# A change to a kernel

A Trainium2 kernel in Tile for eight cores. Each change is traced through the code before it is run; then its result is given, and at the end why.

## The inputs

From the reference program:

~~~python
kernel_name = 'mk_xattn_ffn_d1_seqx_r4_c7e211'
~~~

The reference program's inputs, by name, type and shape, before any split over the cores:

~~~text
x: bfloat16 [4, 512, 1024]
ctx_4096: bfloat16 [4, 64, 1024]
L0_xattn_Wq: bfloat16 [1536, 1024]
L0_xattn_Wk: bfloat16 [384, 1024]
L0_xattn_Wv: bfloat16 [384, 1024]
L0_xattn_Wo: bfloat16 [1024, 1536]
L0_ffn_w_gate: bfloat16 [2752, 1024]
L0_ffn_w_up: bfloat16 [2752, 1024]
L0_ffn_w_down: bfloat16 [1024, 2752]
~~~

## The kernel

This version passes the check below.

~~~python
from contextlib import ExitStack
from concourse import mybir, bass
from concourse.masks import make_identity
from concourse.libnrt import PhysicalAddress, get_dma_mask_from_physical, logical_to_physical_core_id
BF = mybir.dt.bfloat16
F32 = mybir.dt.float32
I8 = mybir.dt.int8
ALU = mybir.AluOpType
AF = mybir.ActivationFunctionType
X = mybir.AxisListType.X
POOL = mybir.EngineType.Pool
SCALE = 96.0 ** -0.5
GROUPS = [list(range(8))]
def input_shard_spec():
    eight = ("core_a", "core_b", "hbm")
    return {
        "x": (("core_a", "core_b"), None, None),
        "ctx_4096": (("core_a", "core_b"), None, None),
        "L0_xattn_Wq": ("hbm", None),
        "L0_xattn_Wk": ("hbm", None),
        "L0_xattn_Wv": ("hbm", None),
        "L0_xattn_Wo": (eight, None),
        "L0_ffn_w_gate": (eight, None),
        "L0_ffn_w_up": (eight, None),
        "L0_ffn_w_down": (eight, None),
    }
def kernel(tc, ins, outs):
    nc = tc.nc
    out = outs[0]
    x, ctx = ins["x"], ins["ctx_4096"]
    Wq, Wk, Wv, Wo = (ins["L0_xattn_" + n] for n in ("Wq", "Wk", "Wv", "Wo"))
    Wg, Wu, Wd = (ins["L0_ffn_w_" + n] for n in ("gate", "up", "down"))
    V, S, G, T = nc.vector, nc.scalar, nc.gpsimd, nc.tensor
    es = ExitStack()
    P0 = es.enter_context(tc.sbuf_pool(name="p0", bufs=1))
    idt = P0.tile([128, 128], BF, name="idt")
    make_identity(nc, idt[:])
    half = P0.tile([128, 1], F32, name="half")
    G.memset(half[:], -0.5)
    gu_all = P0.tile([128, 2, 8, 8, 344], BF, name="gu_all")
    x1 = [P0.tile([128, 1024], F32, name="x1_%d" % c) for c in range(2)]
    xqT = [P0.tile([128, 8, 128], BF, name="xqT%d" % c) for c in range(2)]
    sx = [P0.tile([128, 1], F32, name="sx%d" % c) for c in range(2)]
    wsend = [P0.tile([128, 2752], BF, name="ws%d" % i) for i in range(2)]
    dsend = P0.tile([128, 22, 128], BF, name="dsend")
    def layernorm(pool, src, dst):
        st = pool.tile([128, 12], F32, name="bnst", bufs=3)
        mv = pool.tile([128, 4], F32, name="bnmv", bufs=3)
        V.bn_stats(st[:, 0:6], src[:, 0:512])
        V.bn_stats(st[:, 6:12], src[:, 512:1024])
        V.bn_aggr(mv[:, 0:2], st[:])
        V.tensor_scalar(mv[:, 2:3], mv[:, 1:2], 1e-5, None, ALU.add)
        G.tensor_tensor(mv[:, 3:4], mv[:, 2:3], half[:], ALU.pow)
        V.tensor_scalar(dst, src, mv[:, 0:1], mv[:, 3:4], ALU.subtract, ALU.mult)
    def absmax_scale(pool, am, s):
        n = s.shape[0]
        inv = pool.tile([128, 1], F32, name="inv", bufs=4)
        V.tensor_scalar(s, am, 1.0 / 127.0, 1e-8, ALU.mult, ALU.max)
        V.reciprocal(inv[0:n, :], s)
        return inv[0:n, :]
    def copy(eng, dst, src):
        if eng == "s":
            S.copy(dst, src)
        else:
            V.tensor_copy(dst, src)
    ae = ExitStack()
    A = ae.enter_context(tc.sbuf_pool(name="att", bufs=1))
    wo_all = A.tile([128, 8, 12, 128], BF, name="wo_all")
    aorecv = [A.tile([128, 12, 128], BF, name="aorecv%d" % c) for c in range(2)]
    wosend = A.tile([128, 12, 128], BF, name="wosend")
    qT = A.tile([128, 8, 512], BF, name="qT")
    kT = A.tile([128, 2, 576], BF, name="kT")
    v = A.tile([128, 4, 2, 97], BF, name="v")
    vc = A.tile([128, 2, 2, 97], BF, name="vc")
    xo = A.tile([128, 2, 1024], BF, name="xo")
    ee = ExitStack()
    E = ee.enter_context(tc.sbuf_pool(name="early", bufs=1, side="right"))
    PE1 = ee.enter_context(tc.psum_pool(name="ps1", bufs=1))
    pid = nc.sync.partition_id()
    G.memset(v[:, :, :, 96:97], 1.0)
    G.memset(vc[:], 0.0)
    G.memset(vc[0:64, 0, :, 96:97], 1.0)
    G.memset(vc[64:128, 1, :, 96:97], 1.0)
    G.memset(dsend[:, 21, :], 0.0)
    def nat(*parts):
        a = E.tile([128, 1024], BF, name="nat", bufs=8)
        for (r0, n, w, src) in parts:
            nc.sync.dma_start(out=a[r0:r0 + n, 0:w], in_=src)
        return a
    def bank():
        return PE1.tile([128, 512], F32, name="bk", bufs=8)
    def transpose_blocks(mk, src, rows, dst, ncol=8, evict="s"):
        t = mk()[:].bitcast(BF).rearrange("p (k r) -> p k r", k=8)
        for k in range(ncol):
            T.transpose(t[:, k, 0:rows], src[0:rows, k * 128:(k + 1) * 128], idt[0:rows, 0:rows])
        copy(evict, dst, t[:, 0:ncol, 0:rows])
    xnT = E.tile([128, 8, 640], BF, name="xnT")
    wkT = E.tile([128, 8, 192], BF, name="wkT")
    wvT = E.tile([128, 8, 192], BF, name="wvT")
    def xtile(t):
        a = nat((0, 128, 1024, x[0, t * 128:(t + 1) * 128, :]))
        layernorm(E, a, a[:])
        transpose_blocks(bank, a, 128, xnT[:, :, t * 128:(t + 1) * 128], evict="vs"[t % 2])
    def load_kv(W, wT):
        for g in range(2):
            a = nat((0, 96, 1024, W[g * 96:(g + 1) * 96, :]))
            transpose_blocks(bank, a, 96, wT[:, :, g * 96:(g + 1) * 96])
    xtile(0)
    xtile(1)
    cx = nat((0, 64, 1024, ctx[0]), (64, 64, 1024, ctx[0]))
    transpose_blocks(bank, cx, 128, xnT[:, :, 512:640])
    xtile(2)
    load_kv(Wk, wkT)
    xtile(3)
    psc = bank()
    for g in range(2):
        ps = bank()
        lt = [wkT[:, k, g * 96:g * 96 + 96] for k in range(8)]
        for k in range(8):
            T.matmul(ps[0:96, :], lhsT=lt[k], rhs=xnT[:, k, 0:512], start=k == 0, stop=k == 7)
        for k in range(8):
            T.matmul(psc[0:96, g * 64:g * 64 + 64], lhsT=lt[k], rhs=xnT[:, k, 512:576], start=k == 0, stop=k == 7)
        V.tensor_copy(kT[0:96, g, 0:512], ps[0:96, :])
    V.tensor_copy(kT[0:96, :, 512:576], psc[0:96, 0:128].rearrange("p (g n) -> p g n", g=2))
    load_kv(Wv, wvT)
    def q_chunk(g, j):
        r0 = (4 * g + 3) * 96 + 32 * j
        a = nat((0, 96, 1024, Wq[(4 * g + j) * 96:(4 * g + j + 1) * 96, :]), (96, 32, 1024, Wq[r0:r0 + 32, :]))
        wT = E.tile([128, 8, 128], BF, name="wT", bufs=2)
        transpose_blocks(bank, a, 128, wT[:])
        ps = bank()
        for k in range(8):
            T.matmul(ps[:], lhsT=wT[:, k, :], rhs=xnT[:, k, 0:512], start=k == 0, stop=k == 7)
        S.activation(qT[0:96, 4 * g + j, :], ps[0:96, :], AF.Copy, scale=SCALE)
        V.tensor_scalar(qT[32 * j:32 * j + 32, 4 * g + 3, :], ps[96:128, :], SCALE, None, ALU.mult)
    def scales(a, rows, widths):
        am = E.tile([128, 4], F32, name="wam", bufs=4)
        for i, (t, w) in enumerate(zip(a, widths)):
            V.tensor_reduce(out=am[0:rows, i:i + 1], in_=t[0:rows, 0:w], axis=X, op=ALU.max, apply_absolute_value=True)
        if len(a) > 1:
            V.tensor_reduce(out=am[0:rows, 3:4], in_=am[0:rows, 0:len(a)], axis=X, op=ALU.max)
        m = am[0:rows, 3:4] if len(a) > 1 else am[0:rows, 0:1]
        s = am[0:rows, 3:4]
        return s, absmax_scale(E, m, s)
    def requant(a, rows, n, s, inv):
        i8 = E.tile([128, 1024], I8, name="wi8", bufs=1)
        S.activation(i8[0:rows, 0:n], a[0:rows, 0:n], AF.Copy, scale=inv)
        dq = E.tile([128, 1024], BF, name="wdq", bufs=2)
        V.tensor_scalar(dq[0:rows, 0:n], i8[0:rows, 0:n], s, None, ALU.mult)
        return dq
    cc_cm = tc.collective(
        replica_groups=GROUPS,
        shared_outs=[wo_all[:], gu_all[:, 0], gu_all[:, 1], aorecv[0][:], aorecv[1][:]], sems=5)
    cc = cc_cm.__enter__()
    def prep_wo():
        w0 = nat((0, 128, 1024, Wo[:, 0:1024]))
        w1 = nat((0, 128, 512, Wo[:, 1024:1536]))
        transpose_blocks(bank, w0, 128, wosend[:, 0:8, :], evict="v")
        transpose_blocks(bank, w1, 128, wosend[:, 8:12, :], ncol=4)
        i_wo = cc.remote_dma_broadcast_einops(
            wo_all[:].rearrange("p r k o -> p r (k o)"), wosend[:].rearrange("p k o -> p (k o)"),
            remote_sem=cc.sems[0], repeat="R p f -> S p R f")
        cc.wait_inc(cc.sems[0], i_wo, acquire=[wo_all[:]])
    def prep_gu(wi, W, t):
        snd = wsend[wi][:].rearrange("p (k r) -> p k r", k=8)
        rows = 128 if t < 2 else 88
        a = nat((0, rows, 1024, W[t * 128:t * 128 + rows, :]))
        s, inv = scales([a], rows, [1024])
        dq = requant(a, rows, 1024, s, inv)
        transpose_blocks(bank, dq, rows, snd[:, :, t * 128:t * 128 + rows], evict="sv"[t % 2])
        if t == 2:
            inc = cc.remote_dma_broadcast_einops(
                gu_all[:, wi].rearrange("p r k o -> p r (k o)"), wsend[wi][:],
                remote_sem=cc.sems[1 + wi], repeat="R p f -> S p R f")
            cc.wait_inc(cc.sems[1 + wi], inc, acquire=[gu_all[:, wi]])
    for t in range(5):
        ps = bank()
        for k in range(8):
            T.matmul(ps[:, 0:192], lhsT=xnT[:, k, t * 128:(t + 1) * 128], rhs=wvT[:, k, :], start=k == 0, stop=k == 7)
        pv = ps[:, 0:192].rearrange("p (g d) -> p g d", g=2)
        if t < 4:
            S.copy(v[:, t, :, 0:96], pv)
        else:
            S.copy(vc[0:64, 0, :, 0:96], pv[0:64])
            S.copy(vc[64:128, 1, :, 0:96], pv[64:128])
    for j in range(3):
        q_chunk(0, j)
        prep_gu(0, Wg, j)
    for j in range(3):
        q_chunk(1, j)
        prep_gu(1, Wu, j)
    prep_wo()
    for c in range(2):
        nc.sync.dma_start(out=xo[:, c, :], in_=x[0, bass.ds((pid % 2) * 128 + c * 256, 128), :])
    dn = [nat((0, 128, w, Wd[:, c0:c0 + w])) for (c0, w) in ((0, 1024), (1024, 1024), (2048, 704))]
    s, inv = scales(dn, 128, (1024, 1024, 704))
    for i, w in enumerate((1024, 1024, 704)):
        dq = requant(dn[i], 128, w, s, inv)
        t = bank()[:].bitcast(BF).rearrange("p (k r) -> p k r", k=8)
        nb = w // 128
        for k in range(nb):
            T.transpose(t[:, k, :], dq[:, k * 128:(k + 1) * 128], idt[:])
        copy("sv"[i % 2], dsend[:, 8 * i:8 * i + nb, :], t[:, 0:nb, :])
        if i == 2:
            T.transpose(t[0:64, nb, :], dq[:, 640:704], idt[:])
            S.copy(dsend[0:64, 21, :], t[0:64, nb, :])
    ee.close()
    le = ExitStack()
    L = le.enter_context(tc.sbuf_pool(name="late", bufs=1, side="right", reuse_waits="tile"))
    PS = le.enter_context(tc.psum_pool(name="ps2", bufs=1, reuse_waits="tile"))
    aosend = [L.tile([128, 2, 6, 128], BF, name="aosend%d" % c) for c in range(2)]
    pairs = [(q, g, hp) for q in range(4) for g in range(2) for hp in range(2)]
    sc, at, atT, pvt, osb = {}, {}, {}, {}, {}
    def scores(i):
        q, g, hp = pairs[i]
        ps = sc[i] = PS.tile([128, 1536], F32, name="sc", bufs=2)
        nm = L.tile([128, 2], F32, name="nm", bufs=4)
        a = at[i] = L.tile([128, 1152], BF, name="at", bufs=3)
        lt = [qT[0:96, 4 * g + 2 * hp + e, q * 128:(q + 1) * 128] for e in range(2)]
        T.matmul(ps[:, 0:512], lhsT=lt[0], rhs=kT[0:96, g, 0:512], start=True, stop=True)
        T.matmul(ps[:, 512:576], lhsT=lt[0], rhs=kT[0:96, g, 512:576], start=True, stop=True)
        T.matmul(ps[:, 960:1024], lhsT=lt[1], rhs=kT[0:96, g, 512:576], start=True, stop=True)
        T.matmul(ps[:, 1024:1536], lhsT=lt[1], rhs=kT[0:96, g, 0:512], start=True, stop=True)
        for e in range(2):
            win = ps[:, 0:576] if e == 0 else ps[:, 960:1536]
            V.tensor_reduce(out=nm[:, e:e + 1], in_=win, axis=X, op=ALU.max, negate=True)
            S.activation(a[:, e * 576:(e + 1) * 576], win, AF.Exp, bias=nm[:, e:e + 1])
    def trans(i, gi=None):
        a = at[i] if i < n else None
        spare = sc[min(i, n - 1)][:].bitcast(BF)
        cx = spare[:, 1152:1280]
        ob = spare[:, 1280:1664]
        if a:
            mm = PS.tile([128, 8, 128], BF, name="mm", bufs=1)
            o = atT[i] = L.tile([128, 9, 128], BF, name="atT", bufs=2)
            T.transpose(cx, a[:, 512:640], idt[:])
            for b in range(8):
                T.transpose(mm[:, b, :], a[:, (b + b // 4) * 128:(b + b // 4 + 1) * 128], idt[:])
        if gi is not None:
            for j in range(3):
                T.transpose(ob[:, j * 128:(j + 1) * 128], osb[gi][:, j * 128:(j + 1) * 128], idt[:])
        if a:
            V.tensor_copy(o[:, 0:5, :], mm[:, 0:5, :])
            S.copy(o[:, 5:8, :], mm[:, 5:8, :])
            S.copy(o[:, 8, :], cx)
        if gi is not None:
            q, g, _ = pairs[2 * gi]
            S.copy(aosend[q // 2][:, q % 2, 3 * g:3 * g + 3, :], ob.rearrange("p (j t) -> p j t", j=3))
    def pvs(i):
        q, g, hp = pairs[i]
        if hp == 0:
            pvt[i // 2] = PS.tile([128, 512], F32, name="pv", bufs=1)
        p = pvt[i // 2]
        for e in range(2):
            o = p[:, (2 * hp + e) * 97:(2 * hp + e + 1) * 97]
            for b in range(4):
                T.matmul(o, lhsT=atT[i][:, 4 * e + b, :], rhs=v[:, b, g, :], start=b == 0, stop=False)
            T.matmul(o, lhsT=atT[i][:, 8, :], rhs=vc[:, e, g, :], start=False, stop=True)
        if hp == 1:
            o4 = p[:, 0:388].rearrange("p (h d) -> p h d", h=4)
            rc = L.tile([128, 4, 1], F32, name="rc", bufs=2)
            V.reciprocal(rc[:], o4[:, :, 96:97])
            ob = osb[i // 2] = L.tile([128, 384], BF, name="osb", bufs=2)
            V.tensor_tensor(ob[:].rearrange("p (h d) -> p h d", h=4), o4[:, :, 0:96], rc[:].to_broadcast([128, 4, 96]), ALU.mult)
    def exchange(c):
        for arm in tc.SwitchCoreId([POOL], n=256):
            r = arm.logical % 8
            h = r % 2
            for tgt, par in ((r ^ 1, 1 - h), (r, h)):
                phys = logical_to_physical_core_id(arm.logical - r + tgt, arm.node_id_4, trn_type="TRN2")
                pa = PhysicalAddress.from_phys(phys, node_id=arm.node_id_4)
                cc.remote_dma(aorecv[c][:, 6 * h:6 * h + 6, :], aosend[c][:, par], remote_sem=cc.sems[3 + c],
                              pid=pa.pnc, routing_id=pa.rid,
                              dma_engine_mask=get_dma_mask_from_physical(arm.pa.phys, phys))
        cc.wait_inc(cc.sems[3 + c], 32, acquire=[aorecv[c][:]])
    def wo_proj(c):
        ps = PS.tile([128, 1536], F32, name="sc", bufs=2)
        for hf in range(2):
            hs = slice(hf * 512, (hf + 1) * 512)
            for kk in range(12):
                T.matmul(ps[:, hs], lhsT=aorecv[c][:, kk, :], rhs=wo_all[:, 4 * hf:4 * hf + 4, kk, :],
                         start=kk == 0, stop=kk == 11)
            V.tensor_tensor(x1[c][:, hs], ps[:, hs], xo[:, c, hs], ALU.add)
    xq = {}
    def ln2(c):
        xc = L.tile([128, 1024], F32, name="xc", bufs=1)
        layernorm(L, x1[c], xc[:])
        am = L.tile([128, 1], F32, name="xam", bufs=2)
        V.tensor_reduce(out=am[:], in_=xc[:], axis=X, op=ALU.max, apply_absolute_value=True)
        inv = absmax_scale(L, am[:], sx[c][:])
        i8 = L.tile([128, 1024], I8, name="xi8", bufs=1)
        S.activation(i8[:], xc[:], AF.Copy, scale=inv)
        xq[c] = L.tile([128, 1024], BF, name="xq", bufs=2)
        V.tensor_copy(xq[c][:], i8[:])
    def xq_trans(c):
        mk = lambda: PS.tile([128, 512], F32, name="mm", bufs=1)
        transpose_blocks(mk, xq[c], 128, xqT[c][:], evict="v")
    n = len(pairs)
    with tc.manual_schedule(engines={mybir.EngineType.PE}):
        scores(0)
        for i in range(n + 2):
            if i + 1 < n:
                scores(i + 1)
            gi = (i - 3) // 2 if i >= 3 and i % 2 == 1 else None
            trans(i, gi)
            if gi is not None and gi % 4 == 3:
                exchange(gi // 4)
            if 1 <= i <= n:
                pvs(i - 1)
        wo_proj(0)
        ln2(0)
        wo_proj(1)
        ln2(1)
        xq_trans(0)
        xq_trans(1)
    cc_cm.__exit__(None, None, None)
    le.close()
    ae.close()
    F = es.enter_context(tc.sbuf_pool(name="ffn", bufs=1, reuse_waits="tile"))
    PF = es.enter_context(tc.psum_pool(name="ps3", bufs=1, reuse_waits="tile"))
    down_all = F.tile([128, 8, 22, 128], BF, name="down_all")
    with tc.collective(replica_groups=GROUPS, shared_outs=[down_all[:]], sems=1) as c2:
        inc = c2.remote_dma_broadcast_einops(
            down_all[:].rearrange("p r k o -> p r (k o)"), dsend[:].rearrange("p k o -> p (k o)"),
            remote_sem=c2.sems[0], repeat="R p f -> S p R f")
        c2.wait_inc(c2.sems[0], inc, acquire=[down_all[:]])
    hq = {}
    def gate_up(c):
        h = F.tile([128, 2752], F32, name="h", bufs=2)
        hm = F.tile([128, 8], F32, name="hm", bufs=2)
        for R in range(8):
            ps = PF.tile([128, 1024], F32, name="gu", bufs=3)
            for wi in range(2):
                for k in range(8):
                    T.matmul(ps[:, wi * 512:wi * 512 + 344], lhsT=xqT[c][:, k, :], rhs=gu_all[:, wi, R, k, :],
                             start=k == 0, stop=k == 7)
            sil = F.tile([128, 344], F32, name="sil", bufs=2)
            S.activation(sil[:], ps[:, 0:344], AF.Silu, scale=sx[c][:])
            hs = h[:, R * 344:(R + 1) * 344]
            V.scalar_tensor_tensor(hs, ps[:, 512:856], sx[c][:], sil[:], ALU.mult, ALU.mult)
            V.tensor_reduce(out=hm[:, R:R + 1], in_=hs, axis=X, op=ALU.max, apply_absolute_value=True)
        am = F.tile([128, 1], F32, name="ham", bufs=2)
        sh = F.tile([128, 1], F32, name="sh", bufs=2)
        V.tensor_reduce(out=am[:], in_=hm[:], axis=X, op=ALU.max)
        inv = absmax_scale(F, am[:], sh[:])
        q = F.tile([128, 2816], BF, name="hq", bufs=1)
        G.memset(q[:, 2752:2816], 0.0)
        for (c0, w) in ((0, 1024), (1024, 1024), (2048, 704)):
            i8 = F.tile([128, 1024], I8, name="hi8", bufs=2)
            S.activation(i8[:, 0:w], h[:, c0:c0 + w], AF.Copy, scale=inv)
            V.tensor_copy(q[:, c0:c0 + w], i8[:, 0:w])
        hq[c] = (q, sh)
    def down(c, w, done):
        q, sh = hq[c]
        hqT = F.tile([128, 22, 128], BF, name="hqT", bufs=2)
        mk = lambda: PF.tile([128, 512], F32, name="mm", bufs=2)
        for i, (c0, nb) in enumerate(((0, 8), (8, 8), (16, 6))):
            transpose_blocks(mk, q[:, c0 * 128:(c0 + nb) * 128], 128, hqT[:, c0:c0 + nb, :], ncol=nb, evict="vsv"[i])
        y = F.tile([128, 1024], BF, name="y", bufs=2)
        for p in range(1024 // w):
            hs = slice(p * w, (p + 1) * w)
            ps = PF.tile([128, 512], F32, name="gu", bufs=3)
            for k in range(22):
                T.matmul(ps[:, 0:w], lhsT=hqT[:, k, :], rhs=down_all[:, p * w // 128:(p + 1) * w // 128, k, :],
                         start=k == 0, stop=k == 21)
            V.scalar_tensor_tensor(y[:, hs], ps[:, 0:w], sh[:], x1[c][:, hs], ALU.mult, ALU.add)
            done(y, hs)
    gate_up(0)
    gate_up(1)
    fin = gu_all[:].rearrange("p a r k o -> p (a r k o)")[:, 0:16384].rearrange("p (c r d) -> p c r d", c=2, r=8)
    with tc.collective(replica_groups=GROUPS, shared_outs=[fin], sems=6) as c3:
        def send(c, sem):
            def f(y, hs):
                sm = sem.pop(0)
                for arm in tc.SwitchCoreId([POOL], n=256):
                    r = arm.logical % 8
                    phys = logical_to_physical_core_id(arm.logical - r, arm.node_id_4, trn_type="TRN2")
                    pa = PhysicalAddress.from_phys(phys, node_id=arm.node_id_4)
                    full = get_dma_mask_from_physical(arm.pa.phys, phys)
                    bits = [e for e in range(16) if full >> e & 1][:8]
                    c3.remote_dma(fin[:, c, r, hs], y[:, hs], remote_sem=sm, pid=pa.pnc, routing_id=pa.rid,
                                  dma_engine_mask=sum(1 << e for e in bits))
                    if r == 0:
                        c3.wait_inc(sm, 64, acquire=[fin[:, c, :, hs]])
                for r in range(8):
                    t0 = (2 * c + r % 2) * 128
                    [nc.sync, nc.scalar][r % 2].dma_start(out=out[r // 2, t0:t0 + 128, hs], in_=fin[:, c, r, hs])
            return f
        down(0, 512, send(0, list(c3.sems[0:2])))
        down(1, 256, send(1, list(c3.sems[2:6])))
    es.close()
~~~

## The check

Each version is built for the chip and then run in the instruction-level simulator with its race detector on. The run must end, and the outputs must be finite and agree with the reference within bounds. A version can fail by a data race, a semaphore race, a deadlock, NaN or inf, wrong values, a read of memory that it has not written, or a refusal by the build. The simulator fills memory that was never written with NaN and refuses most reads of bytes that still belong to an earlier tile. Tile gives a tile its slot at its first write; tiles of one tag take their slots in the order in which the code first writes them, while other ready work may be reordered; a deadlock over slots is found when the kernel is built.

## Change 1, to the kernel above

~~~diff
--- before.py
+++ after.py
@@ -37,7 +37,7 @@
     make_identity(nc, idt[:])
     half = P0.tile([128, 1], F32, name="half")
     G.memset(half[:], -0.5)
-    gu_all = P0.tile([128, 2, 8, 8, 344], BF, name="gu_all")
+    gu_all = [P0.tile([128, 8, 8, 344], BF, name="gu_all%d" % i) for i in range(2)]
     x1 = [P0.tile([128, 1024], F32, name="x1_%d" % c) for c in range(2)]
     xqT = [P0.tile([128, 8, 128], BF, name="xqT%d" % c) for c in range(2)]
     sx = [P0.tile([128, 1], F32, name="sx%d" % c) for c in range(2)]
@@ -66,7 +66,7 @@
     ae = ExitStack()
     A = ae.enter_context(tc.sbuf_pool(name="att", bufs=1))
     wo_all = A.tile([128, 8, 12, 128], BF, name="wo_all")
-    aorecv = [A.tile([128, 12, 128], BF, name="aorecv%d" % c) for c in range(2)]
+    aorecv = [A.tile([128, 1536], BF, name="aorecv%d" % c) for c in range(2)]
     wosend = A.tile([128, 12, 128], BF, name="wosend")
     qT = A.tile([128, 8, 512], BF, name="qT")
     kT = A.tile([128, 2, 576], BF, name="kT")
@@ -82,8 +82,10 @@
     G.memset(vc[0:64, 0, :, 96:97], 1.0)
     G.memset(vc[64:128, 1, :, 96:97], 1.0)
     G.memset(dsend[:, 21, :], 0.0)
-    def nat(*parts):
-        a = E.tile([128, 1024], BF, name="nat", bufs=8)
+    scratch = gu_all[1][:].rearrange("p r k o -> p (r k o)")
+    def slot(i):
+        return scratch[:, i * 1024:(i + 1) * 1024]
+    def load(a, *parts):
         for (r0, n, w, src) in parts:
             nc.sync.dma_start(out=a[r0:r0 + n, 0:w], in_=src)
         return a
@@ -97,21 +99,35 @@
     xnT = E.tile([128, 8, 640], BF, name="xnT")
     wkT = E.tile([128, 8, 192], BF, name="wkT")
     wvT = E.tile([128, 8, 192], BF, name="wvT")
+    xt = [load(slot(t), (0, 128, 1024, x[0, t * 128:(t + 1) * 128, :])) for t in range(2)]
+    cx = load(slot(4), (0, 64, 1024, ctx[0]), (64, 64, 1024, ctx[0]))
+    xt += [load(slot(t), (0, 128, 1024, x[0, t * 128:(t + 1) * 128, :])) for t in range(2, 4)]
+    wkv = [load(slot(5 + 2 * i + g), (0, 96, 1024, W[g * 96:(g + 1) * 96, :])) for i, W in enumerate((Wk, Wv)) for g in range(2)]
+    wq = []
+    for i in range(6):
+        g, j = i // 3, i % 3
+        r0 = (4 * g + 3) * 96 + 32 * j
+        wq.append(load(slot(9 + i), (0, 96, 1024, Wq[(4 * g + j) * 96:(4 * g + j + 1) * 96, :]), (96, 32, 1024, Wq[r0:r0 + 32, :])))
+    wo_nat = load(E.tile([128, 1536], BF, name="wo_nat"), (0, 128, 1536, Wo[:, :]))
+    gu_nat = [[load(E.tile([128, 1024], BF, name="gun%d%d" % (wi, t)), (0, 128 if t < 2 else 88, 1024, W[t * 128:min(344, t * 128 + 128), :]))
+               for t in range(3)] for wi, W in enumerate((Wg, Wu))]
+    dn_nat = load(E.tile([128, 2752], BF, name="dn"), (0, 128, 2752, Wd[:, :]))
+    for c in range(2):
+        nc.sync.dma_start(out=xo[:, c, :], in_=x[0, bass.ds((pid % 2) * 128 + c * 256, 128), :])
     def xtile(t):
-        a = nat((0, 128, 1024, x[0, t * 128:(t + 1) * 128, :]))
-        layernorm(E, a, a[:])
+        a = xt[t]
+        layernorm(E, a, a)
         transpose_blocks(bank, a, 128, xnT[:, :, t * 128:(t + 1) * 128], evict="vs"[t % 2])
-    def load_kv(W, wT):
+    def prep_kv(i, wT):
         for g in range(2):
-            a = nat((0, 96, 1024, W[g * 96:(g + 1) * 96, :]))
-            transpose_blocks(bank, a, 96, wT[:, :, g * 96:(g + 1) * 96])
+            transpose_blocks(bank, wkv[2 * i + g], 96, wT[:, :, g * 96:(g + 1) * 96])
     xtile(0)
     xtile(1)
-    cx = nat((0, 64, 1024, ctx[0]), (64, 64, 1024, ctx[0]))
     transpose_blocks(bank, cx, 128, xnT[:, :, 512:640])
     xtile(2)
-    load_kv(Wk, wkT)
     xtile(3)
+    prep_kv(0, wkT)
+    prep_kv(1, wvT)
     psc = bank()
     for g in range(2):
         ps = bank()
@@ -122,12 +138,9 @@
             T.matmul(psc[0:96, g * 64:g * 64 + 64], lhsT=lt[k], rhs=xnT[:, k, 512:576], start=k == 0, stop=k == 7)
         V.tensor_copy(kT[0:96, g, 0:512], ps[0:96, :])
     V.tensor_copy(kT[0:96, :, 512:576], psc[0:96, 0:128].rearrange("p (g n) -> p g n", g=2))
-    load_kv(Wv, wvT)
     def q_chunk(g, j):
-        r0 = (4 * g + 3) * 96 + 32 * j
-        a = nat((0, 96, 1024, Wq[(4 * g + j) * 96:(4 * g + j + 1) * 96, :]), (96, 32, 1024, Wq[r0:r0 + 32, :]))
-        wT = E.tile([128, 8, 128], BF, name="wT", bufs=2)
-        transpose_blocks(bank, a, 128, wT[:])
+        wT = slot(15 + 3 * g + j).rearrange("p (k r) -> p k r", k=8)
+        transpose_blocks(bank, wq[3 * g + j], 128, wT)
         ps = bank()
         for k in range(8):
             T.matmul(ps[:], lhsT=wT[:, k, :], rhs=xnT[:, k, 0:512], start=k == 0, stop=k == 7)
@@ -150,13 +163,11 @@
         return dq
     cc_cm = tc.collective(
         replica_groups=GROUPS,
-        shared_outs=[wo_all[:], gu_all[:, 0], gu_all[:, 1], aorecv[0][:], aorecv[1][:]], sems=5)
+        shared_outs=[wo_all[:], gu_all[0][:], gu_all[1][:], aorecv[0][:], aorecv[1][:]], sems=5)
     cc = cc_cm.__enter__()
     def prep_wo():
-        w0 = nat((0, 128, 1024, Wo[:, 0:1024]))
-        w1 = nat((0, 128, 512, Wo[:, 1024:1536]))
-        transpose_blocks(bank, w0, 128, wosend[:, 0:8, :], evict="v")
-        transpose_blocks(bank, w1, 128, wosend[:, 8:12, :], ncol=4)
+        transpose_blocks(bank, wo_nat[:, 0:1024], 128, wosend[:, 0:8, :], evict="v")
+        transpose_blocks(bank, wo_nat[:, 1024:1536], 128, wosend[:, 8:12, :], ncol=4)
         i_wo = cc.remote_dma_broadcast_einops(
             wo_all[:].rearrange("p r k o -> p r (k o)"), wosend[:].rearrange("p k o -> p (k o)"),
             remote_sem=cc.sems[0], repeat="R p f -> S p R f")
@@ -164,15 +175,15 @@
     def prep_gu(wi, W, t):
         snd = wsend[wi][:].rearrange("p (k r) -> p k r", k=8)
         rows = 128 if t < 2 else 88
-        a = nat((0, rows, 1024, W[t * 128:t * 128 + rows, :]))
+        a = gu_nat[wi][t]
         s, inv = scales([a], rows, [1024])
         dq = requant(a, rows, 1024, s, inv)
         transpose_blocks(bank, dq, rows, snd[:, :, t * 128:t * 128 + rows], evict="sv"[t % 2])
         if t == 2:
             inc = cc.remote_dma_broadcast_einops(
-                gu_all[:, wi].rearrange("p r k o -> p r (k o)"), wsend[wi][:],
+                gu_all[wi][:].rearrange("p r k o -> p r (k o)"), wsend[wi][:],
                 remote_sem=cc.sems[1 + wi], repeat="R p f -> S p R f")
-            cc.wait_inc(cc.sems[1 + wi], inc, acquire=[gu_all[:, wi]])
+            cc.wait_inc(cc.sems[1 + wi], inc, acquire=[gu_all[wi][:]])
     for t in range(5):
         ps = bank()
         for k in range(8):
@@ -183,16 +194,13 @@
         else:
             S.copy(vc[0:64, 0, :, 0:96], pv[0:64])
             S.copy(vc[64:128, 1, :, 0:96], pv[64:128])
-    for j in range(3):
-        q_chunk(0, j)
-        prep_gu(0, Wg, j)
-    for j in range(3):
-        q_chunk(1, j)
-        prep_gu(1, Wu, j)
+    for i in range(6):
+        q_chunk(i // 3, i % 3)
     prep_wo()
-    for c in range(2):
-        nc.sync.dma_start(out=xo[:, c, :], in_=x[0, bass.ds((pid % 2) * 128 + c * 256, 128), :])
-    dn = [nat((0, 128, w, Wd[:, c0:c0 + w])) for (c0, w) in ((0, 1024), (1024, 1024), (2048, 704))]
+    for wi, W in enumerate((Wg, Wu)):
+        for t in range(3):
+            prep_gu(wi, W, t)
+    dn = [dn_nat[:, c0:c0 + w] for (c0, w) in ((0, 1024), (1024, 1024), (2048, 704))]
     s, inv = scales(dn, 128, (1024, 1024, 704))
     for i, w in enumerate((1024, 1024, 704)):
         dq = requant(dn[i], 128, w, s, inv)
@@ -208,9 +216,11 @@
     le = ExitStack()
     L = le.enter_context(tc.sbuf_pool(name="late", bufs=1, side="right", reuse_waits="tile"))
     PS = le.enter_context(tc.psum_pool(name="ps2", bufs=1, reuse_waits="tile"))
-    aosend = [L.tile([128, 2, 6, 128], BF, name="aosend%d" % c) for c in range(2)]
+    aosend = [L.tile([128, 768], BF, name="aosend%d" % q) for q in range(4)]
     pairs = [(q, g, hp) for q in range(4) for g in range(2) for hp in range(2)]
-    sc, at, atT, pvt, osb = {}, {}, {}, {}, {}
+    sc, at, atT, mp = {}, {}, {}, {}
+    def mp_tile():
+        return PS.tile([128, 512], F32, name="mp", bufs=2)
     def scores(i):
         q, g, hp = pairs[i]
         ps = sc[i] = PS.tile([128, 1536], F32, name="sc", bufs=2)
@@ -225,43 +235,34 @@
             win = ps[:, 0:576] if e == 0 else ps[:, 960:1536]
             V.tensor_reduce(out=nm[:, e:e + 1], in_=win, axis=X, op=ALU.max, negate=True)
             S.activation(a[:, e * 576:(e + 1) * 576], win, AF.Exp, bias=nm[:, e:e + 1])
-    def trans(i, gi=None):
-        a = at[i] if i < n else None
-        spare = sc[min(i, n - 1)][:].bitcast(BF)
-        cx = spare[:, 1152:1280]
-        ob = spare[:, 1280:1664]
-        if a:
-            mm = PS.tile([128, 8, 128], BF, name="mm", bufs=1)
-            o = atT[i] = L.tile([128, 9, 128], BF, name="atT", bufs=2)
-            T.transpose(cx, a[:, 512:640], idt[:])
-            for b in range(8):
-                T.transpose(mm[:, b, :], a[:, (b + b // 4) * 128:(b + b // 4 + 1) * 128], idt[:])
-        if gi is not None:
-            for j in range(3):
-                T.transpose(ob[:, j * 128:(j + 1) * 128], osb[gi][:, j * 128:(j + 1) * 128], idt[:])
-        if a:
-            V.tensor_copy(o[:, 0:5, :], mm[:, 0:5, :])
-            S.copy(o[:, 5:8, :], mm[:, 5:8, :])
-            S.copy(o[:, 8, :], cx)
-        if gi is not None:
-            q, g, _ = pairs[2 * gi]
-            S.copy(aosend[q // 2][:, q % 2, 3 * g:3 * g + 3, :], ob.rearrange("p (j t) -> p j t", j=3))
+    def trans(i):
+        a = at[i]
+        mp[i] = mp_tile()
+        m0 = mp[i][:].bitcast(BF)[:, 0:512].rearrange("p (b t) -> p b t", b=4)
+        m1 = sc[i][:].bitcast(BF)[:, 2048:2688].rearrange("p (b t) -> p b t", b=5)
+        o = atT[i] = L.tile([128, 9, 128], BF, name="atT", bufs=2)
+        for b in range(9):
+            T.transpose(m0[:, b, :] if b < 4 else m1[:, b - 4, :], a[:, b * 128:(b + 1) * 128], idt[:])
+        S.copy(o[:, 0:4, :], m0)
+        V.tensor_copy(o[:, 4:9, :], m1)
     def pvs(i):
         q, g, hp = pairs[i]
-        if hp == 0:
-            pvt[i // 2] = PS.tile([128, 512], F32, name="pv", bufs=1)
-        p = pvt[i // 2]
+        p = mp[i][:, 256:450]
         for e in range(2):
-            o = p[:, (2 * hp + e) * 97:(2 * hp + e + 1) * 97]
+            o = p[:, e * 97:(e + 1) * 97]
             for b in range(4):
-                T.matmul(o, lhsT=atT[i][:, 4 * e + b, :], rhs=v[:, b, g, :], start=b == 0, stop=False)
-            T.matmul(o, lhsT=atT[i][:, 8, :], rhs=vc[:, e, g, :], start=False, stop=True)
-        if hp == 1:
-            o4 = p[:, 0:388].rearrange("p (h d) -> p h d", h=4)
-            rc = L.tile([128, 4, 1], F32, name="rc", bufs=2)
-            V.reciprocal(rc[:], o4[:, :, 96:97])
-            ob = osb[i // 2] = L.tile([128, 384], BF, name="osb", bufs=2)
-            V.tensor_tensor(ob[:].rearrange("p (h d) -> p h d", h=4), o4[:, :, 0:96], rc[:].to_broadcast([128, 4, 96]), ALU.mult)
+                T.matmul(o, lhsT=atT[i][:, 5 * e + b, :], rhs=v[:, b, g, :], start=b == 0, stop=False)
+            T.matmul(o, lhsT=atT[i][:, 4, :], rhs=vc[:, e, g, :], start=False, stop=True)
+        o2 = p.rearrange("p (h d) -> p h d", h=2)
+        rc = L.tile([128, 2, 1], F32, name="rc", bufs=2)
+        V.reciprocal(rc[:], o2[:, :, 96:97])
+        hd = (4 * g + 2 * hp) * 96
+        if i % 2:
+            for e in range(2):
+                S.activation(aosend[q][:, hd + e * 96:hd + e * 96 + 96], o2[:, e, 0:96], AF.Copy, scale=rc[:, e, :])
+        else:
+            V.tensor_tensor(aosend[q][:, hd:hd + 192].rearrange("p (h d) -> p h d", h=2), o2[:, :, 0:96],
+                            rc[:].to_broadcast([128, 2, 96]), ALU.mult)
     def exchange(c):
         for arm in tc.SwitchCoreId([POOL], n=256):
             r = arm.logical % 8
@@ -269,21 +270,24 @@
             for tgt, par in ((r ^ 1, 1 - h), (r, h)):
                 phys = logical_to_physical_core_id(arm.logical - r + tgt, arm.node_id_4, trn_type="TRN2")
                 pa = PhysicalAddress.from_phys(phys, node_id=arm.node_id_4)
-                cc.remote_dma(aorecv[c][:, 6 * h:6 * h + 6, :], aosend[c][:, par], remote_sem=cc.sems[3 + c],
+                cc.remote_dma(aorecv[c][:, 768 * h:768 * h + 768], aosend[2 * c + par][:], remote_sem=cc.sems[3 + c],
                               pid=pa.pnc, routing_id=pa.rid,
                               dma_engine_mask=get_dma_mask_from_physical(arm.pa.phys, phys))
         cc.wait_inc(cc.sems[3 + c], 32, acquire=[aorecv[c][:]])
     def wo_proj(c):
+        aoT = L.tile([128, 12, 128], BF, name="aoT", bufs=2)
+        transpose_blocks(mp_tile, aorecv[c][:, 0:1024], 128, aoT[:, 0:8, :], evict="v")
+        transpose_blocks(mp_tile, aorecv[c][:, 1024:1536], 128, aoT[:, 8:12, :], ncol=4)
         ps = PS.tile([128, 1536], F32, name="sc", bufs=2)
         for hf in range(2):
             hs = slice(hf * 512, (hf + 1) * 512)
             for kk in range(12):
-                T.matmul(ps[:, hs], lhsT=aorecv[c][:, kk, :], rhs=wo_all[:, 4 * hf:4 * hf + 4, kk, :],
+                T.matmul(ps[:, hs], lhsT=aoT[:, kk, :], rhs=wo_all[:, 4 * hf:4 * hf + 4, kk, :],
                          start=kk == 0, stop=kk == 11)
             V.tensor_tensor(x1[c][:, hs], ps[:, hs], xo[:, c, hs], ALU.add)
     xq = {}
     def ln2(c):
-        xc = L.tile([128, 1024], F32, name="xc", bufs=1)
+        xc = L.tile([128, 1024], F32, name="xc", bufs=2)
         layernorm(L, x1[c], xc[:])
         am = L.tile([128, 1], F32, name="xam", bufs=2)
         V.tensor_reduce(out=am[:], in_=xc[:], axis=X, op=ALU.max, apply_absolute_value=True)
@@ -293,20 +297,20 @@
         xq[c] = L.tile([128, 1024], BF, name="xq", bufs=2)
         V.tensor_copy(xq[c][:], i8[:])
     def xq_trans(c):
-        mk = lambda: PS.tile([128, 512], F32, name="mm", bufs=1)
-        transpose_blocks(mk, xq[c], 128, xqT[c][:], evict="v")
+        transpose_blocks(mp_tile, xq[c], 128, xqT[c][:], evict="v")
     n = len(pairs)
     with tc.manual_schedule(engines={mybir.EngineType.PE}):
         scores(0)
-        for i in range(n + 2):
-            if i + 1 < n:
-                scores(i + 1)
-            gi = (i - 3) // 2 if i >= 3 and i % 2 == 1 else None
-            trans(i, gi)
-            if gi is not None and gi % 4 == 3:
-                exchange(gi // 4)
-            if 1 <= i <= n:
+        scores(1)
+        for i in range(n + 1):
+            if i < n:
+                trans(i)
+            if i > 0:
                 pvs(i - 1)
+                if i % 8 == 0:
+                    exchange(i // 8 - 1)
+            if i + 2 < n:
+                scores(i + 2)
         wo_proj(0)
         ln2(0)
         wo_proj(1)
@@ -332,7 +336,7 @@
             ps = PF.tile([128, 1024], F32, name="gu", bufs=3)
             for wi in range(2):
                 for k in range(8):
-                    T.matmul(ps[:, wi * 512:wi * 512 + 344], lhsT=xqT[c][:, k, :], rhs=gu_all[:, wi, R, k, :],
+                    T.matmul(ps[:, wi * 512:wi * 512 + 344], lhsT=xqT[c][:, k, :], rhs=gu_all[wi][:, R, k, :],
                              start=k == 0, stop=k == 7)
             sil = F.tile([128, 344], F32, name="sil", bufs=2)
             S.activation(sil[:], ps[:, 0:344], AF.Silu, scale=sx[c][:])
@@ -367,7 +371,7 @@
             done(y, hs)
     gate_up(0)
     gate_up(1)
-    fin = gu_all[:].rearrange("p a r k o -> p (a r k o)")[:, 0:16384].rearrange("p (c r d) -> p c r d", c=2, r=8)
+    fin = gu_all[0][:].rearrange("p r k o -> p (r k o)")[:, 0:16384].rearrange("p (c r d) -> p c r d", c=2, r=8)
     with tc.collective(replica_groups=GROUPS, shared_outs=[fin], sems=6) as c3:
         def send(c, sem):
             def f(y, hs):
~~~

### Trace

1. Hunks in order.
   - `gu_all` becomes two tiles `[128, 8, 8, 344]`.
   - `aorecv` becomes `[128, 1536]`.
   - `nat` goes; `scratch` views `gu_all[1]`, with `slot(i)` of 1024 columns.
   - All loads move to the front: slots 0-14, `wo_nat`, `gun..`, `dn`, `xo`.
   - `xtile` and `prep_kv` read the slots.
   - `q_chunk` writes `wT` into slots 15-20.
   - `shared_outs`, the gate/up broadcasts and the acquires name `gu_all[wi]`.
   - The six `q_chunk` calls run first, then `prep_wo`, then `prep_gu`.
   - `aosend` becomes four `[128, 768]` tiles; tag `mp` (2 bufs) replaces `mm` and `pv`.
   - `trans`, `pvs`, `exchange`, `wo_proj` and the pair loop are rewritten; `xc` gets 2 bufs.
   - `fin` views `gu_all[0]`.

2. Space during the early phase, since the kernel is nearly full.
   - P0: 88064 + 8192 + 4096 + 11008 + 5632 + 256 and small tiles, about 117350.
   - A: 24576 + 6144 + 3072 + 8192 + 2304 + 1552 + 776 + 4096 = 50712.
   - E: `xnT` 10240, `wkT` and `wvT` 6144, `wo_nat` 3072, six `gun` 12288, `dn` 5504, `wi8` 1024, `wdq` 4096, statistics about 544, in all 42912.
   - The total is about 210974. The Trainium skill on SBUF gives 224 - 16, about 208 KiB. It fits by about 2 KB. Against the old E (`nat` 16384 and `wT` 4096 gone, 20864 added) growth is 384 bytes.
   - L: 6144 + 8192 + 6912 + 4608 + 6144 + 1024 + 4096 = 37116 plus small tiles, below the roughly 44900 left beside P0 and A.

3. Slot bounds and contents. `scratch` has 8*8*344 = 22016 columns; slot 20 ends at 21504.
   - Slots 0-3 hold x, 4 holds ctx twice, 5-8 Wk/Wv (rows 0:96 loaded and only 0:96 transposed), 9-14 Wq with rows 0:96 and 96:128.
   - For i=4: g=1, j=1, `r0` = 7*96+32 = 704, as before.
   - `gun` t=2 loads 256:344, 88 rows, and `rows` is 88.
   - `dn[2]` is `dn_nat[:, 2048:2752]`, 704 wide.
   - Every read is covered by an earlier write under the same name.

4. PSUM of the attention phase. `sc` is 3 banks times 2, `mp` 1 bank times 2: 8 banks.
   - `m1` is bf16 2048:2688, or fp32 1024:1344, in the third bank of `sc[i]`. That bank held scores of head e=1. Does a transpose overwrite scores still needed? Both readers, the max and the Exp, are recorded accesses of that tile before `trans(i)`; the transposes are ordered after them.
   - `m0` is fp32 0:256 of `mp[i]` and the PV output is 256:450, in one bank. The matmul with `start` clears the bank's bits, not data. Every PV matmul group needs `atT[i]`, so all of block e=0 waits on the copy of `m0`, and e=1 starts after e=0 has finished. No open group loses its bits.

5. Block map. `a` columns 0:512 are e=0 self, 512:576 e=0 cross, 576:640 e=1 cross, 640:1152 e=1 self. Blocks 0-3, 4, 5-8 match `5 * e + b` and index 4. Block 4 meets `vc[:, e]`, zero in the other head's half. Values are right.

6. Loop by hand.
   - `scores(0)`, `scores(1)` fill both `sc` slots.
   - i=0: `trans(0)`, then `scores(2)` takes the slot of `sc[0]`, freed by the copy of `m1`.
   - i=7: `trans(7)`, `pvs(6)`, `scores(9)`. `at` holds 7, 8, 9 in 3 bufs; `atT` holds 6 and 7; `mp` holds 6 and 7.
   - i=16: `pvs(15)`, `exchange(1)`.
   - PE order never asks for a slot whose last reader is later on PE. No deadlock.

7. Exchange. `exchange(0)` at i=8 follows `pvs(7)`, so q=0 and q=1 are written. `hd` for g=1, hp=1 is 576, and 576+192 = 768. `aosend[2 * c + par]` is the old `aosend[c][:, par]`. Each receiver gets one send from itself and one from `r ^ 1`, 2*16 = 32 increments, matching `wait_inc(..., 32`. The destination halves are 768*h. `wo_proj` transposes 12 blocks of token-major data into `aoT`, which equals the old layout. The odd-i `S.activation` scale `rc[:, e, :]` is a `[128, 1]` operand; legal.

8. Collective on `gu_all[1]`. What local accesses of that buffer lie inside the collective? `cc = cc_cm.__enter__()` stands after `prep_kv` but before the six `q_chunk` calls. After it:
   - `transpose_blocks(bank, wq[3 * g + j], 128, wT)` reads slots 9-14 and writes 15-20;
   - `T.matmul(ps[:], lhsT=wT[:, k, :], ...)` reads 15-20.
   Both lie in `gu_all[1]`, named in `shared_outs` as a destination of peers.

9. Who orders a peer's Wu broadcast after those accesses? A peer issues `remote_dma_broadcast_einops(gu_all[wi][:]...)` with wi=1 after its own `prep_gu(1, Wu, 2)`, whose inputs are its own `gun12` and `wsend[1]`. `wait_inc(cc.sems[1 + wi], inc, acquire=[gu_all[wi][:]])` orders local readers after arrival, not arrival after earlier local readers. The signal from this core that the peer waits for before that send is the collective's readiness for `shared_outs`. If it belongs to the entry, it covers the loads and `prep_kv`, traced before it, and not the six `q_chunk` calls traced after it. The line where readiness is emitted is not printed; were it tied to the first send, `prep_wo()` comes after all `q_chunk` calls and the hazard would close.

10. Does another path close it? The `aorecv` exchange comes later than the broadcasts. The Wo broadcast waits of the peer concern arrival at the peer; the peer's Wu send does not read `wo_all`. In-core program order says nothing across cores. A slow core still transposing slot 14 can receive a peer's Wu rows: peer r writes columns r*2752 to r*2752+2752, so r=5 covers 13760:16512, over slots 13-15. The overlap in bytes is real.

11. Other shared buffers: `gu_all[0]`, `wo_all` and `aorecv` have no local access before their acquire. `fin` on `gu_all[0]` (16384 of 22016 columns) is entered after both `gate_up` calls were traced, so its readiness covers their reads. `gu_all[1]` is not reused there.

12. Weighing. Space, PSUM, slots, layout and counts close. The remaining exposure is the use of `gu_all[1]` as staging after the collective over it has been entered. With readiness given at entry, remote writes of Wu and the local `q_chunk` accesses have no order, and the race detector would report them before values are compared. The doubt is where readiness is emitted. The forecast is a data race.

Verdict before the run: it fails with a data race (chance of passing: 35 in 100).

### Result

The version failed with a data race.

~~~text
concourse.bass_interp.WorkerRaceCondition: Worker process crashed during simulation: 1 (exit code 1), 2 (exit code 1), 3 (exit code 1), 4 (exit code 1), 5 (exit code 1), 6 (exit code 1), 8 (exit code 1)
Worker 1 raised bass_rust.RaceCondition: Multi-core race on gu_all1_105: prior op issued by core 0, current op issued by core 6 (detected on core 0)
WRITE(gu_all1_105) without proper synchronization with prior op READ(gu_all1_105) which is core 0 PE instruction #339, but this WRITE is only synchronized with core 0 PE instructions through #144.
Prior Instruction I-5347 :  PE Ldweights in=[dt.bfloat16@gu_all1_105_set+16512:[[22016, 128], [1, 128]]] tile_size=(128, 128) tile_position=(0, 0)  layer=timed_kernel
Current Instruction I-657 :  PL RemoteDMABroadcastHostgenTriggerAnt wait:S[Activation_88]>=37 out=[dt.bfloat16@gu_all1_105_set:[[22016, 128], [1, 22016]]] in=[dt.bfloat16@ws1_113_set:[[2752, 128], [1, 2752]]] contiguous_bytes=5504 remote_sem=103 remote_sem_name=collective_2_88 local_sem_update=SyncUpdate(sync_type='semaphore', id=124, ant_name='DMAHOSTGEN3_88', update_mode='sem-add-imm', update_value=16, update_reg=None) src_stride_d=0 src_stride_i=262144 src_stride_j=0 dst_stride_s=5504 dst_stride_i=262144 dst_stride_j=0 dim_i=128 dim_j=1 dst_shared=False cce=0 cce_dtype=0 replica_group_size= [cut]
Prior Instruction Traceback:
File "kernel.py", line 198, in kernel
q_chunk(i // 3, i % 3)
File "kernel.py", line 146, in q_chunk
T.matmul(ps[:], lhsT=wT[:, k, :], rhs=xnT[:, k, 0:512], start=k == 0, stop=k == 7)
Current Instruction Traceback:
File "kernel.py", line 202, in kernel
prep_gu(wi, W, t)
File "kernel.py", line 183,
~~~

## Trying a fix

Steps 8 and 9 found it. #144 closes the 72 two-instruction transposes through `prep_kv`, hence readiness at entry; #339, reading +16512, is `q_chunk(0, 1)` at k=1 in slot 16, where core 6's rows begin (6*2752). All six chunks must precede entry.

~~~diff
--- before.py
+++ after.py
@@ -162,4 +162,6 @@
         V.tensor_scalar(dq[0:rows, 0:n], i8[0:rows, 0:n], s, None, ALU.mult)
         return dq
+    for i in range(6):
+        q_chunk(i // 3, i % 3)
     cc_cm = tc.collective(
         replica_groups=GROUPS,
@@ -195,6 +197,4 @@
             S.copy(vc[0:64, 0, :, 0:96], pv[0:64])
             S.copy(vc[64:128, 1, :, 0:96], pv[64:128])
-    for i in range(6):
-        q_chunk(i // 3, i % 3)
     prep_wo()
     for wi, W in enumerate((Wg, Wu)):
~~~

With the `q_chunk` loop traced before entry, the collective's readiness covers every local read and write of slots 0 to 20, so a peer's Wu rows come after them. The chunks need only `xnT` and `wq`, both traced earlier; the V projection now follows them and takes the same `bk` banks. No space total or count changes. The rewritten attention phase may still hide a fault that the first run did not reach; by hand it closes. Chance of passing: 87 in 100.

The patched version passed the check.

The pass bears out that the race goes away when the local use of the staging slots is traced before the collective is entered. It does not prove the attention hunks one by one, and the patched version was not run on a chip. The patch cures the fault and keeps the staging; readiness now waits for all six chunks. "need only `xnT` and `wq`" omits `idt`, also written earlier. Moving the entry below the unmoved `q_chunk` loop would give these accesses the same order.

## Why change 1 failed

The rule is that a collective's readiness, the signal a peer waits for, covers the local accesses to `shared_outs` traced before the entry. It comes from the message's two instruction numbers and the run of the patched version. Before the change, `nat` and `wT` were private tiles, and `gu_all` had no local access before its acquire.

On a chip this can do harm: a core lagging behind core 6 would multiply with Wu data in place of Wq. How often is not run.

The trace in hindsight. The forecast was right. Steps 8 and 9 decided it. Step 9 left open where readiness is emitted; the message and the pass of the patched version settle that doubt for entry. Two numbers are false. Step 2 gives the sum for L as "37116"; the listed terms add to 37120, still below the roughly 44900, so the space conclusion stands. Step 10 says "13760:16512, over slots 13-15"; slot 16 starts at 16384, so the range covers slots 13-16. The runs showed no second fault.

To carry over. When a change puts local data into bytes of `shared_outs` that peers write, check that every local read and write of that data is traced before the collective is entered, or that another signal orders the peers' writes after it, because a later `acquire=` does not hold back a peer's write.
